# A change to a kernel

A Trainium2 kernel in Tile for eight cores. Each change is traced through the code before it is run; then its result is given, and at the end why.

## The inputs

From the reference program:

~~~python
kernel_name = 'mk_xattn_ffn_d1_seqx_r2_6991c6'
~~~

The reference program's inputs, by name, type and shape, before any split over the cores:

~~~text
x: bfloat16 [4, 1024, 512]
ctx_1024: bfloat16 [4, 1024, 512]
L0_xattn_Wq: bfloat16 [512, 512]
L0_xattn_bq: bfloat16 [512]
L0_xattn_Wk: bfloat16 [512, 512]
L0_xattn_bk: bfloat16 [512]
L0_xattn_Wv: bfloat16 [512, 512]
L0_xattn_bv: bfloat16 [512]
L0_xattn_Wo: bfloat16 [512, 512]
L0_xattn_bo: bfloat16 [512]
L0_ffn_clip_x: bfloat16 [1]
L0_ffn_clip_down: bfloat16 [1]
L0_ffn_w_gate: bfloat16 [1408, 512]
L0_ffn_w_up: bfloat16 [1408, 512]
L0_ffn_w_down: bfloat16 [512, 1408]
~~~

## The kernel

This version passes the check below.

~~~python
import ml_dtypes
import numpy as np
import concourse.bass as bass
import concourse.tile as tile
from concourse import mybir
from concourse.libnrt import (
    PhysicalAddress,
    get_dma_mask_from_physical,
    logical_to_physical_core_id,
)
F32 = mybir.dt.float32
BF16 = mybir.dt.bfloat16
I8 = mybir.dt.int8
ALU = mybir.AluOpType
ACTF = mybir.ActivationFunctionType
AX = mybir.AxisListType
I32 = mybir.dt.int32
BIG = 1.0e25
ENG = mybir.EngineType
D = 512
H = 16
DH = 32
SCALE = DH ** -0.5
NI = 11
NPBF = ml_dtypes.bfloat16
def input_shard_spec():
    b = ("core_a", "core_b")
    e = ("core_a", "core_b", "hbm")
    return {
        "x": (b, None, None),
        "ctx_1024": (b, None, None),
        "L0_ffn_w_down": (e, None),
    }
def kernel(tc, ins, outs):
    nc = tc.nc
    out = outs[0]
    x, ctx = ins["x"], ins["ctx_1024"]
    group = [list(range(8))]
    def core_target(arm, rank):
        base = arm.logical - arm.logical % 8
        phys = logical_to_physical_core_id(base + rank, arm.node_id_4, trn_type="TRN2")
        pa = PhysicalAddress.from_phys(phys, node_id=arm.node_id_4)
        mask = get_dma_mask_from_physical(int(arm) % 128, phys)
        return pa, mask
    pid = nc.partition_id()
    par = pid % 2
    from contextlib import ExitStack
    with ExitStack() as es:
        sb = es.enter_context(tc.sbuf_pool(name="sb", bufs=1))
        dr = None
        def T(shape, dt, name, **kw):
            return sb.tile(shape, dt, name=name, **kw)
        kT_own = T([128, 4, 512], BF16, "kT_own")
        kT_par = T([128, 4, 512], BF16, "kT_par")
        v_own = T([128, 4, H, DH + 1], BF16, "v_own")
        v_par = T([128, 4, H, DH + 1], BF16, "v_par")
        wgu_all = T([128, 8, 3, 4, 128], BF16, "wgu_all")
        wd_all = T([128, 8, NI, 64], BF16, "wd_all")
        mx1_all = T([1, 8, 1], F32, "mx1_all")
        mx2_all = T([1, 8, 1], F32, "mx2_all")
        outg = [T([128, 8, 512], BF16, f"outg{t}") for t in range(4)]
        chunks = [(0, 0, 256), (0, 256, 512), (1, 0, 512), (2, 0, 512), (3, 0, 512)]
        cc = es.enter_context(
            tc.collective(
                replica_groups=group,
                shared_outs=[kT_par[:], v_par[:], wgu_all[:], wd_all[:], mx1_all[:], mx2_all[:]]
                + [o[:] for o in outg],
                sems=7 + len(chunks),
            )
        )
        s_k0, s_k1, s_v, s_wgu, s_wd, s_m1, s_m2, *s_out = cc.sems
        c_in = T([128, 4, D], BF16, "c_in")
        x_in = T([128, 4, D], BF16, "x_in")
        cv = ctx[0].rearrange("(s p h) d -> h p s d", h=2, p=128)
        xv = x[0].rearrange("(s p h) d -> h p s d", h=2, p=128)
        wts = {}
        def load_w(n, eng):
            w = T([128, 4, D], BF16, n, tag=n)
            eng.dma_start(out=w[:], in_=ins["L0_xattn_" + n][:, :].rearrange("(k p) n -> p k n", p=128))
            wts[n] = w
        id_d = nc.inline_tensor(np.eye(128, dtype=np.float32).astype(NPBF), name="id_tab")
        warm = T([128, 512], BF16, "warm")
        nc.vector.memset(warm[:], 0.0)
        with tc.manual_schedule(engines={ENG.SP, ENG.Activation}):
            idf_d = nc.inline_tensor(np.eye(128, dtype=np.float32), name="idf_tab")
            ident = T([128, 128], BF16, "ident")
            for arm in tc.SwitchCoreId([ENG.SP, ENG.Activation], n=512):
                hh = arm.logical % 2
                for src, dst in ((xv, x_in), (cv, c_in)):
                    for q0, eng in ((0, nc.sync), (2, nc.scalar)):
                        eng.dma_start(out=dst[:, q0 : q0 + 2], in_=src[hh, :, q0 : q0 + 2])
                    if src is xv:
                        nc.sync.dma_start(out=ident[:], in_=id_d[:, :])
            load_w("Wk", nc.scalar)
            bqT = T([128, 4], BF16, "bqT")
            bkT = T([128, 4], BF16, "bkT")
            nc.sync.dma_start(out=bkT[:], in_=ins["L0_xattn_bk"][:].rearrange("(g p) -> p g", p=128))
            nc.sync.dma_start(out=bqT[:], in_=ins["L0_xattn_bq"][:].rearrange("(g p) -> p g", p=128))
            load_w("Wq", nc.sync)
            load_w("Wv", nc.sync)
            bv_b = T([128, D], BF16, "bv_b")
            bo_b = T([128, D], BF16, "bo_b")
            nc.sync.dma_start(out=bv_b[:], in_=ins["L0_xattn_bv"][:].unsqueeze(0).broadcast_to([128, D]))
            wg_in = T([128, 3, D], BF16, "wg_in")
            wd_in = T([64, 128 * NI], BF16, "wd_in")
            for arm in tc.SwitchCoreId([ENG.SP], n=512):
                rk = arm.logical % 8
                r6 = rk % 6
                for m, n, r0 in ((0, "L0_ffn_w_gate", 128 * rk), (1, "L0_ffn_w_up", 128 * rk),
                                 (2, "L0_ffn_w_gate" if r6 < 3 else "L0_ffn_w_up", 1024 + 128 * (r6 % 3))):
                    nc.sync.dma_start(out=wg_in[:, m], in_=ins[n][r0 : r0 + 128, :])
            nc.sync.dma_start(out=wd_in[:], in_=ins["L0_ffn_w_down"][:, :])
            load_w("Wo", nc.sync)
            nc.sync.dma_start(out=bo_b[:], in_=ins["L0_xattn_bo"][:].unsqueeze(0).broadcast_to([128, D]))
            clipv = T([128, 2], BF16, "clipv")
            nc.sync.dma_start(out=clipv[:, 0:1], in_=ins["L0_ffn_clip_x"][:].unsqueeze(0).broadcast_to([128, 1]))
            nc.sync.dma_start(out=clipv[:, 1:2], in_=ins["L0_ffn_clip_down"][:].unsqueeze(0).broadcast_to([128, 1]))
            mk = np.zeros((2, 128, 2, 128), np.float32)
            for hh in range(2):
                for ti, kh in enumerate((hh, 1 - hh)):
                    kk = kh + 2 * np.arange(128)[:, None]
                    qq = hh + 2 * np.arange(128)[None, :]
                    mk[hh, :, ti, :] = (qq >= kk)
            mk_d = nc.inline_tensor(mk.reshape(2, 128, 256).astype(NPBF), name="mk_tab")
            mask = T([128, 2, 128], BF16, "mask")
            nc.sync.dma_start(
                out=mask[:].rearrange("p t q -> p (t q)"),
                in_=mk_d[:, :, :][bass.ds(par, 1)].rearrange("o p q -> (o p) q"),
            )
            identf = T([128, 128], F32, "identf")
            nc.sync.dma_start(out=identf[:], in_=idf_d[:, :])
        ones1 = T([1, 128], F32, "ones1")
        nc.vector.memset(ones1[:], 1.0)
        ones1b = T([1, 128], BF16, "ones1b")
        nc.vector.memset(ones1b[:], 1.0)
        onesp = T([128, 1], F32, "onesp")
        nc.vector.memset(onesp[:], 1.0)
        mhalf = T([128, 4], F32, "mhalf")
        nc.vector.memset(mhalf[:], -0.5)
        psA = ExitStack()
        psS = psA.enter_context(tc.psum_pool(name="psS", bufs=2))
        psN = psA.enter_context(tc.psum_pool(name="psN", bufs=2))
        psP = psA.enter_context(tc.psum_pool(name="psP", bufs=2))
        qp = es.enter_context(tc.sbuf_pool(name="qp", bufs=2))
        frA = ExitStack()
        pb = frA.enter_context(tc.sbuf_pool(name="pb", bufs=8))
        def pp(shape, dt):
            return psP.tile(shape, dt, name="pp", tag="pp")
        nacc = [0]
        def pa(shape, dt):
            nacc[0] += 1
            return pp(shape, dt) if nacc[0] % 2 else psN.tile(shape, dt, name="acc", tag="acc")
        def transp(src_blocks, dst, evac, alloc=None):
            pt = (alloc or pp)([128, 4, 128], BF16)
            for k, s in enumerate(src_blocks):
                nc.tensor.transpose(pt[:, k, :], s, ident[:])
            evac(dst, pt[:])
        def ev_dve(dst, src):
            nc.vector.tensor_copy(out=dst, in_=src)
        def ev_act(dst, src):
            nc.scalar.copy(out=dst, in_=src)
        def partner_send(dst, src, sem):
            for arm in tc.SwitchCoreId([ENG.Pool], n=512):
                r = arm.logical % 8
                pa, msk = core_target(arm, r ^ 1)
                cc.remote_dma(dst, src, remote_sem=sem, pid=pa.pnc, routing_id=pa.rid, dma_engine_mask=msk)
        def ln_rs(mv, rs, t0, nt, pfx):
            ve = T([128, 4], F32, pfx + f"_ve{t0}")
            nc.vector.tensor_scalar(out=ve[:, t0 : t0 + nt], in0=mv[:, t0 : t0 + nt, 1], scalar1=1e-5, scalar2=None, op0=ALU.add)
            nc.gpsimd.tensor_tensor(out=rs[:, t0 : t0 + nt], in0=ve[:, t0 : t0 + nt], in1=mhalf[:, t0 : t0 + nt], op=ALU.pow)
        cT = T([128, 4, 512], BF16, "cT")
        mv1 = T([128, 4, 2], F32, "mv1")
        rs1 = T([128, 4], F32, "rs1")
        st1 = T([128, 4, 6], F32, "st1")
        xn = T([128, 4, D], BF16, "xn")
        xnT = T([128, 4, 512], BF16, "xnT")
        qbd = T([128, 4, H, 128], BF16, "qbd")
        xres = T([128, 4, D], F32, "xres")
        bkf = T([128, 4], F32, "bkf")
        sig = T([128, 2], F32, "sig")
        kTs = (kT_own, kT_par)
        vs = (v_own, v_par)
        rd_all = T([128, 4, H], F32, "rd_all")
        x1 = xres
        st2 = T([128, 4, 6], F32, "st2")
        mv2 = T([128, 4, 2], F32, "mv2")
        rs2 = T([128, 4], F32, "rs2")
        xn2 = T([128, 4, D], BF16, "xn2", tag="Wv")
        xnT2 = T([128, 4, 512], BF16, "xnT2", tag="Wk")
        pm1 = T([128, 5], F32, "pm1")
        def k_proj(m):
            pk = pp([128, 512], F32) if m >= 2 else psS.tile([128, 512], F32, name="sc", tag="sc")
            for k in range(4):
                nc.tensor.matmul(pk[:], lhsT=wts["Wk"][:, k, 128 * m : 128 * m + 128], rhs=cT[:, k, :],
                                 start=(k == 0), stop=(k == 3))
            nc.scalar.activation(out=kT_own[:, m, :], in_=pk[:], func=ACTF.Identity, bias=bkf[:, m : m + 1])
        def k_send(m, sem):
            partner_send(kT_par[:, m : m + 2], kT_own[:, m : m + 2], sem)
            cc.wait_inc(sem, 16, acquire=[kT_par[:, m : m + 2]])
        def q_proj(m):
            pq = pp([128, 512], F32)
            for k in range(4):
                nc.tensor.matmul(pq[:], lhsT=wts["Wq"][:, k, 128 * m : 128 * m + 128], rhs=xnT[:, k, :],
                                 start=(k == 0), stop=(k == 3))
            qT = qp.tile([128, 4, 128], BF16, name="qT", tag="qT")
            nc.vector.tensor_scalar(out=qT[:], in0=pq[:].rearrange("p (t q) -> p t q", q=128), scalar1=bqT[:, m : m + 1],
                                    scalar2=None, op0=ALU.add)
            for j in range(4):
                r = slice(32 * j, 32 * j + 32)
                nc.vector.tensor_copy(out=qbd[r, :, 4 * m + j, :], in_=qT[r])
        def v_proj(t):
            pv_ = pp([128, 512], F32)
            for k in range(4):
                nc.tensor.matmul(pv_[:], lhsT=cT[:, k, 128 * t : 128 * t + 128], rhs=wts["Wv"][:, k, :],
                                 start=(k == 0), stop=(k == 3))
            nc.vector.tensor_tensor(out=v_own[:, t, :, 0:DH], in0=pv_[:].rearrange("p (h d) -> p h d", d=DH),
                                    in1=bv_b[:].rearrange("p (h d) -> p h d", d=DH), op=ALU.add)
        def v_send():
            partner_send(v_par[:], v_own[:], s_v)
            cc.wait_inc(s_v, 16, acquire=[v_par[:]])
        units = []
        for hf in range(2):
            units += [(s, g, s) for s in range(3) for g in (2 * hf, 2 * hf + 1)]
            units += [(3, g, s) for g in (2 * hf, 2 * hf + 1) for s in (3, 0, 1, 2)]
        NU = len(units)
        Ps, accs, a_t = {}, {}, {}
        def scores(i):
            qt, g, seg = units[i]
            sc = psS.tile([128, 2, 4, 128], F32, name="sc", tag="sc")
            for ti in range(2):
                nc.tensor.matmul(sc[:, ti], lhsT=kTs[ti][:, g, 128 * seg : 128 * seg + 128], rhs=qbd[:, qt, 4 * g : 4 * g + 4, :],
                                 start=True, stop=True)
            P = pb.tile([128, 2, 4, 128], BF16, name="P", tag="P")
            nc.scalar.activation(out=P[:], in_=sc[:], func=ACTF.Exp, scale=SCALE)
            if qt == 3 and seg == 3:
                nc.gpsimd.tensor_tensor(out=P[:], in0=P[:], in1=mask[:].unsqueeze(2).broadcast_to([128, 2, 4, 128]), op=ALU.mult)
            Ps[i] = P
        def pv(i):
            P = Ps.pop(i)
            qt, g, seg = units[i]
            first_seg = seg == (3 if qt == 3 else qt)
            last_seg = seg == (2 if qt == 3 else qt)
            hf = g // 2
            if g % 2 == 0 and first_seg:
                accs[0] = psN.tile([128, 8, DH + 1], F32, name="acc", tag="acc")
            acc = accs[0]
            for j in range(4):
                for ti in range(2):
                    nc.tensor.matmul(acc[:, 4 * (g % 2) + j, :], lhsT=P[:, ti, j, :], rhs=vs[ti][:, seg, 4 * g + j, :],
                                     start=(g % 2 == 0 and first_seg and j == 0 and ti == 0), stop=(last_seg and ti == 1),
                                     skip_group_check=True)
            if last_seg and g % 2 == 1:
                if hf == 0:
                    a_t[qt] = pb.tile([128, 512], BF16, name="a_t", tag="a_t", bufs=4)
                rd = rd_all[:, qt, 8 * hf : 8 * hf + 8]
                nc.vector.reciprocal(out=rd, in_=acc[:, :, DH])
                nc.vector.tensor_tensor(out=a_t[qt][:, 256 * hf : 256 * hf + 256].rearrange("p (h d) -> p h d", d=DH),
                                        in0=acc[:, :, 0:DH], in1=rd.unsqueeze(2).broadcast_to([128, 8, DH]), op=ALU.mult)
        aTs, po_ = {}, {}
        def o_a(t, k0=0, k1=4, on_act=False):
            if k0 == 0:
                aTs[t] = pb.tile([128, 4, 128], BF16, name="aT", tag="aT", bufs=3)
            pt = pp([128, 4, 128], BF16)
            for k in range(k0, k1):
                nc.tensor.transpose(pt[:, k, :], a_t[t][:, 128 * k : 128 * k + 128], ident[:])
            (ev_act if on_act else ev_dve)(aTs[t][:, k0:k1], pt[:, k0:k1])
        def o_mm(t, g0, g1, first):
            for g in range(g0, g1):
                nc.tensor.matmul(po_[t][:], lhsT=aTs[t][:, g, :], rhs=wts["Wo"][:, g, :], start=(first and g == 0), stop=(g == 3))
        def o_stats(t, src):
            nc.vector.bn_stats(out=st2[:, t, :], in_=src)
            nc.vector.bn_aggr(out=mv2[:, t, :], in_=st2[:, t, :])
            ln_rs(mv2, rs2, t, 1, "ln2")
        def o_b(t):
            po_[t] = pp([128, 512], F32)
            o_mm(t, 0, 4, True)
            nc.vector.tensor_tensor(out=x1[:, t, :], in0=po_[t][:], in1=xres[:, t, :], op=ALU.add)
            o_stats(t, x1[:, t, :])
        def o_c(t):
            nc.vector.tensor_scalar(out=xn2[:, t, :], in0=x1[:, t, :], scalar1=mv2[:, t, 0:1], scalar2=rs2[:, t : t + 1],
                                    op0=ALU.subtract, op1=ALU.mult)
            nc.vector.tensor_reduce(out=pm1[:, t : t + 1], in_=xn2[:, t, :], axis=AX.X, op=ALU.max, apply_absolute_value=True)
        def o_d(t):
            transp([xn2[:, t, 128 * k : 128 * k + 128] for k in range(4)], xnT2[:, :, 128 * t : 128 * t + 128], ev_dve)
        mxw = T([128, 3], F32, "mxw")
        scw = T([128, 3], F32, "scw")
        inw = T([128, 3], F32, "inw")
        w8 = T([128, 3, D], I8, "w8")
        wq = T([128, 3, D], BF16, "wq")
        own_gu = T([128, 3, 4, 128], BF16, "wgu_own")
        mxd = T([64, 1], F32, "mxd")
        scd = T([64, 1], F32, "scd")
        ind = T([64, 1], F32, "ind")
        wd8 = T([64, 128 * NI], I8, "wd8")
        wdq = T([64, 128 * NI], BF16, "wdq")
        own_d = T([128, NI, 64], BF16, "wd_own")
        def gu_max(m):
            nc.vector.tensor_reduce(out=mxw[:, m : m + 1], in_=wg_in[:, m], axis=AX.X, op=ALU.max, apply_absolute_value=True)
        def gu_scale():
            nc.vector.tensor_scalar(out=scw[:], in0=mxw[:], scalar1=1.0 / 127.0, scalar2=None, op0=ALU.mult)
            nc.vector.reciprocal(out=inw[:], in_=scw[:])
        def gu_quant(m):
            nc.vector.tensor_scalar(out=w8[:, m], in0=wg_in[:, m], scalar1=inw[:, m : m + 1], scalar2=None, op0=ALU.mult)
            nc.vector.tensor_scalar(out=wq[:, m], in0=w8[:, m], scalar1=scw[:, m : m + 1], scalar2=None, op0=ALU.mult)
        def gu_tr(m):
            transp([wq[:, m, 128 * k : 128 * k + 128] for k in range(4)], own_gu[:, m], ev_dve)
        def gu_send():
            inc = cc.remote_dma_broadcast_einops(
                wgu_all[:].rearrange("p r m k c -> p r (m k c)"), own_gu[:].rearrange("p m k c -> p (m k c)"),
                remote_sem=s_wgu, repeat="R p c -> S p R c")
            cc.wait_inc(s_wgu, inc, acquire=[wgu_all[:]])
        def d_quant():
            nc.vector.tensor_reduce(out=mxd[:], in_=wd_in[:], axis=AX.X, op=ALU.max, apply_absolute_value=True)
            nc.vector.tensor_scalar(out=scd[:], in0=mxd[:], scalar1=1.0 / 127.0, scalar2=None, op0=ALU.mult)
            nc.vector.reciprocal(out=ind[:], in_=scd[:])
            nc.vector.tensor_scalar(out=wd8[:], in0=wd_in[:], scalar1=ind[:], scalar2=None, op0=ALU.mult)
            nc.vector.tensor_scalar(out=wdq[:], in0=wd8[:], scalar1=scd[:], scalar2=None, op0=ALU.mult)
        def d_tr():
            for t0, n in ((0, 8), (8, 3)):
                pt = pp([128, 8, 64], BF16)
                for i in range(n):
                    t = t0 + i
                    nc.tensor.transpose(pt[:, i, :], wdq[:, 128 * t : 128 * t + 128], ident[0:64, 0:64])
                nc.vector.tensor_copy(out=own_d[:, t0 : t0 + n, :], in_=pt[:, 0:n, :])
        def d_send():
            inc = cc.remote_dma_broadcast_einops(
                wd_all[:].rearrange("p r t c -> p r (t c)"), own_d[:].rearrange("p t c -> p (t c)"),
                remote_sem=s_wd, repeat="R p c -> S p R c")
            cc.wait_inc(s_wd, inc, acquire=[wd_all[:]])
        def clip_scales():
            nc.scalar.activation(out=sig[:], in_=clipv[:], func=ACTF.Exp, scale=-1.0)
            nc.vector.tensor_scalar(out=sig[:], in0=sig[:], scalar1=1.0, scalar2=None, op0=ALU.add)
            nc.vector.reciprocal(out=sig[:], in_=sig[:])
            nc.vector.tensor_scalar(out=sig[:], in0=sig[:], scalar1=1.0 / 127.0, scalar2=None, op0=ALU.mult)
        def warm_pe(n):
            pw = pp([128, 512], F32)
            for _ in range(n):
                nc.tensor.matmul(pw[:], lhsT=warm[:, 0:128], rhs=warm[:], start=True, stop=True)
        gmin = T([128, 1], F32, "gmin")
        gsum = T([128, 1], F32, "gsum")
        gok = T([128, 1], F32, "gok")
        unsafe = T([1, 1], I32, "unsafe")
        def guard_flags():
            flat = rd_all[:].rearrange("p t h -> p (t h)")
            nc.vector.tensor_reduce(out=gmin[:], in_=flat, axis=AX.X, op=ALU.min)
            nc.vector.tensor_reduce(out=gsum[:], in_=flat, axis=AX.X, op=ALU.add)
            nc.vector.tensor_scalar(out=gok[:], in0=gmin[:], scalar1=1.0 / BIG, scalar2=None, op0=ALU.is_gt)
            nc.vector.scalar_tensor_tensor(out=gok[:], in0=gsum[:], scalar=BIG, in1=gok[:], op0=ALU.is_lt, op1=ALU.mult)
        def guard_count():
            pc = pp([1, 1], F32)
            nc.tensor.matmul(pc[:], lhsT=onesp[:], rhs=gok[:], start=True, stop=True)
            nc.vector.tensor_scalar(out=unsafe[:], in0=pc[:], scalar1=127.5, scalar2=None, op0=ALU.is_lt)
        def redo_attention():
            mT = pb.tile([128, 2, 128], F32, name="mT", tag="mT", bufs=1)
            pt = pp([128, 2, 128], BF16)
            for ti in range(2):
                nc.tensor.transpose(pt[:, ti, :], mask[:, ti, :], ident[:])
            nc.vector.tensor_scalar(out=mT[:], in0=pt[:], scalar1=1.0, scalar2=1.0e30, op0=ALU.subtract, op1=ALU.mult)
            a_f = pb.tile([128, 4, 512], BF16, name="a_f", tag="a_f", bufs=1)
            with tc.For_i(0, H, 1) as h:
                for qt in range(4):
                    segs = (0, 1, 2, 3) if qt == 3 else (qt,)
                    n = len(segs)
                    ps = psS.tile([128, 4, 2, 128], F32, name="sc", tag="sc")
                    for si, seg in enumerate(segs):
                        for ti in range(2):
                            nc.tensor.matmul(
                                ps[:, si, ti, :],
                                lhsT=qbd[:, qt, bass.ds(h, 1), :].rearrange("p o q -> p (o q)"),
                                rhs=kTs[ti][:, bass.ds(h // 4, 1), 128 * seg : 128 * seg + 128].rearrange("p o q -> p (o q)"),
                                start=True, stop=True)
                    if qt == 3:
                        nc.vector.tensor_tensor(out=ps[:, 3], in0=ps[:, 3], in1=mT[:], op=ALU.add)
                    sm = pb.tile([128, 4], F32, name="sm", tag="sm", bufs=2)
                    nc.vector.tensor_reduce(out=sm[:, 0:1], in_=ps[:, 0:n], axis=AX.XYZ, op=ALU.max)
                    nc.vector.tensor_scalar(out=sm[:, 1:2], in0=sm[:, 0:1], scalar1=-SCALE, scalar2=None, op0=ALU.mult)
                    Pq = pb.tile([128, 4, 2, 128], BF16, name="P", tag="P")
                    nc.scalar.activation(out=Pq[:, 0:n], in_=ps[:, 0:n], func=ACTF.Exp, bias=sm[:, 1:2], scale=SCALE,
                                         accum_out=sm[:, 2:3])
                    nc.vector.reciprocal(out=sm[:, 3:4], in_=sm[:, 2:3])
                    pT = pp([128, 4, 2, 128], BF16)
                    for si in range(n):
                        for ti in range(2):
                            nc.tensor.transpose(pT[:, si, ti, :], Pq[:, si, ti, :], ident[:])
                    PT = pb.tile([128, 4, 2, 128], BF16, name="P", tag="P")
                    nc.vector.tensor_copy(out=PT[:, 0:n], in_=pT[:, 0:n])
                    acc = psN.tile([128, DH], F32, name="acc", tag="acc")
                    for si, seg in enumerate(segs):
                        for ti in range(2):
                            nc.tensor.matmul(acc[:], lhsT=PT[:, si, ti, :],
                                             rhs=vs[ti][:, seg, bass.ds(h, 1), 0:DH].rearrange("p o d -> p (o d)"),
                                             start=(si == 0 and ti == 0), stop=(si == n - 1 and ti == 1))
                    nc.vector.tensor_scalar(out=a_f[:, qt, bass.ds(h * DH, DH)], in0=acc[:], scalar1=sm[:, 3:4], scalar2=None,
                                            op0=ALU.mult)
            with tc.For_i(0, 4, 1) as qv:
                def at(ap):
                    return ap[:, bass.ds(qv, 1)].rearrange("p o d -> p (o d)")
                aT = pb.tile([128, 4, 128], BF16, name="aT", tag="aT", bufs=3)
                transp([a_f[:, bass.ds(qv, 1), 128 * k : 128 * k + 128].rearrange("p o d -> p (o d)") for k in range(4)],
                       aT[:], ev_act)
                po = pp([128, 512], F32)
                nc.tensor.matmul(po[:], lhsT=ident[:], rhs=at(x_in), start=True, stop=False)
                nc.tensor.matmul(po[:], lhsT=ones1b[:], rhs=bo_b[0:1, :], start=False, stop=False)
                for g in range(4):
                    nc.tensor.matmul(po[:], lhsT=aT[:, g, :], rhs=wts["Wo"][:, g, :], start=False, stop=(g == 3))
                nc.scalar.copy(out=at(x1), in_=po[:])
                st = pb.tile([128, 12], F32, name="st", tag="st", bufs=1)
                nc.vector.bn_stats(out=st[:, 0:6], in_=po[:])
                nc.vector.bn_aggr(out=st[:, 6:8], in_=st[:, 0:6])
                nc.vector.tensor_scalar(out=st[:, 8:9], in0=st[:, 7:8], scalar1=1e-5, scalar2=None, op0=ALU.add)
                nc.gpsimd.tensor_tensor(out=st[:, 9:10], in0=st[:, 8:9], in1=mhalf[:, 0:1], op=ALU.pow)
                nc.vector.tensor_scalar(out=at(xn2), in0=po[:], scalar1=st[:, 6:7], scalar2=st[:, 9:10],
                                        op0=ALU.subtract, op1=ALU.mult)
                nc.vector.tensor_reduce(out=pm1[:, bass.ds(qv, 1)], in_=at(xn2), axis=AX.X, op=ALU.max,
                                        apply_absolute_value=True)
                transp([xn2[:, bass.ds(qv, 1), 128 * k : 128 * k + 128].rearrange("p o d -> p (o d)") for k in range(4)],
                       xnT2[:, :, bass.ds(qv * 128, 128)], ev_act)
        with tc.manual_schedule(engines={ENG.PE, ENG.Activation, ENG.DVE, ENG.Pool}):
            warm_pe(14)
            nc.gpsimd.memset(qbd[:, :, 0:4, :], 0.0)
            nc.gpsimd.memset(qbd[:, :, 4:8, :], 0.0)
            nc.gpsimd.memset(v_own[:, :, :, DH : DH + 1], 1.0)
            for t0 in (0, 2):
                for t in range(t0, t0 + 2):
                    nc.vector.bn_stats(out=st1[:, t, :], in_=x_in[:, t, :])
                for t in range(t0, t0 + 2):
                    nc.vector.bn_aggr(out=mv1[:, t, :], in_=st1[:, t, :])
                ln_rs(mv1, rs1, t0, 2, "ln1")
            nc.gpsimd.tensor_copy(out=bkf[:], in_=bkT[:])
            def x_norm(t):
                nc.vector.tensor_scalar(out=xn[:, t, :], in0=x_in[:, t, :], scalar1=mv1[:, t, 0:1], scalar2=rs1[:, t : t + 1],
                                        op0=ALU.subtract, op1=ALU.mult)
            def x_tr(t, ev):
                transp([xn[:, t, 128 * k : 128 * k + 128] for k in range(4)], xnT[:, :, 128 * t : 128 * t + 128], ev, pa)
            x_norm(0)
            x_norm(1)
            for t in range(4):
                transp([c_in[:, t, 128 * k : 128 * k + 128] for k in range(4)], cT[:, :, 128 * t : 128 * t + 128],
                       ev_dve if t % 2 else ev_act, pa)
            x_norm(2)
            x_norm(3)
            x_tr(0, ev_act)
            x_tr(1, ev_dve)
            k_proj(0)
            x_tr(2, ev_act)
            x_tr(3, ev_dve)
            k_proj(1)
            k_send(0, s_k0)
            nc.gpsimd.memset(qbd[:, :, 8:12, :], 0.0)
            nc.gpsimd.memset(qbd[:, :, 12:16, :], 0.0)
            q_proj(0)
            q_proj(1)
            def x_res(t):
                nc.gpsimd.tensor_tensor(out=xres[:, t, :], in0=x_in[:, t, :], in1=bo_b[:], op=ALU.add)
            v_proj(0)
            after = {
                0: [lambda: v_proj(1)],
                1: [lambda: v_proj(2), lambda: gu_max(0)],
                2: [lambda: v_proj(3), v_send, lambda: gu_max(1), lambda: gu_max(2), gu_scale],
                3: [lambda: k_proj(2), lambda: gu_quant(0)],
                4: [lambda: k_proj(3), lambda: k_send(2, s_k1), lambda: gu_quant(1)],
                5: [lambda: q_proj(2), lambda: gu_quant(2)],
                6: [lambda: q_proj(3)],
                7: [lambda: gu_tr(0)],
                8: [lambda: gu_tr(1)],
                9: [lambda: gu_tr(2), gu_send, clip_scales],
                10: [lambda: x_res(0), lambda: x_res(1), lambda: x_res(2)],
                11: [d_quant],
                15: [d_tr, d_send],
            }
            after.update({
                19: [lambda: o_a(0, on_act=True)],
                21: [lambda: o_b(0), lambda: o_a(1, on_act=True)],
                23: [lambda: o_b(1), lambda: o_a(2, on_act=True), lambda: o_c(0)],
                25: [lambda: o_b(2), lambda: o_d(0), lambda: o_c(1)],
                26: [lambda: o_a(3, 0, 2)],
                27: [lambda: o_c(2)],
            })
            npv = 0
            for i in range(NU):
                scores(i)
                lag = 7 if i < 7 else max(3, 7 - (i - 6))
                while npv < i - lag + 1:
                    pv(npv)
                    npv += 1
                for f in after.get(i, []):
                    f()
            while npv < NU:
                pv(npv)
                npv += 1
            sg1 = T([1, 2, 128], F32, "sg1")
            for m in range(2):
                nc.vector.tensor_copy(out=sg1[:, m], in_=sig[0:1, m : m + 1].broadcast_to([1, 128]))
            po = po_[3] = pp([128, 512], F32)
            nc.tensor.matmul(po[:], lhsT=ident[:], rhs=x_in[:, 3, :], start=True, stop=False)
            nc.tensor.matmul(po[:], lhsT=ones1b[:], rhs=bo_b[0:1, :], start=False, stop=False)
            o_mm(3, 0, 2, False)
            o_a(3, 2, 4)
            guard_flags()
            loc3 = T([128, 1], F32, "loc3")
            nc.vector.tensor_reduce(out=loc3[:], in_=pm1[:, 0:3], axis=AX.X, op=ALU.max)
            o_mm(3, 2, 4, False)
            nc.scalar.copy(out=x1[:, 3, :], in_=po[:])
            o_stats(3, po[:])
            o_d(1)
            guard_count()
            o_d(2)
            dx = T([128, 512], F32, "dx", tag="cT")
            dmax = T([128, 1], F32, "dmax")
            loc = T([128, 1], F32, "m1_loc")
            nc.vector.tensor_scalar(out=dx[:], in0=x1[:, 3, :], scalar1=mv2[:, 3, 0:1], scalar2=None, op0=ALU.subtract)
            nc.vector.tensor_reduce(out=dmax[:], in_=dx[:], axis=AX.X, op=ALU.max, apply_absolute_value=True)
            nc.vector.tensor_scalar(out=loc[:], in0=dmax[:], scalar1=rs2[:, 3:4], scalar2=loc3[:], op0=ALU.mult, op1=ALU.max)
            snd1 = T([1, 1], F32, "snd1")
            def part_max(loc, snd, mk_ps):
                pt = mk_ps([1, 128], F32)
                nc.tensor.transpose(pt[:], loc[:], identf[:])
                nc.vector.tensor_reduce(out=snd[:], in_=pt[:], axis=AX.X, op=ALU.max)
            warm_pe(2)
            part_max(loc, snd1, pp)
            nc.vector.tensor_scalar(out=xn2[:, 3, :], in0=dx[:], scalar1=rs2[:, 3:4], scalar2=None, op0=ALU.mult)
            transp([xn2[:, 3, 128 * k : 128 * k + 128] for k in range(4)], xnT2[:, :, 384:512], ev_act)
            bad = nc.values_load(unsafe[0:1, 0:1], min_val=0, max_val=1)
            with tc.If(bad > 0):
                redo_attention()
                nc.vector.tensor_reduce(out=loc[:], in_=pm1[:, 0:4], axis=AX.X, op=ALU.max)
                part_max(loc, snd1, pp)
            def exchange(snd, allbuf, sem, pfx, mk_ps, sg1, fill):
                inc = cc.remote_dma_broadcast_einops(allbuf[:], snd[:], remote_sem=sem, repeat="R p c -> S p R c")
                cc.wait_inc(sem, inc, acquire=[allbuf[:]])
                fill()
                pb_ = mk_ps([128, 8], F32)
                nc.tensor.matmul(pb_[:], lhsT=sg1, rhs=allbuf[:].rearrange("p r c -> p (r c)"), start=True, stop=True)
                gm = T([128, 1], F32, pfx + "_gm")
                nc.vector.tensor_reduce(out=gm[:], in_=pb_[:], axis=AX.X, op=ALU.max)
                return gm
            scr = T([128, 1], F32, "scr")
            nc.scalar.activation(out=scr[:], in_=mhalf[:, 0:1], func=ACTF.Silu)
            s1 = exchange(snd1, mx1_all, s_m1, "m1", pp, sg1[:, 0], lambda: warm_pe(3))
            i1 = T([128, 1], F32, "i1")
            nc.vector.reciprocal(out=i1[:], in_=s1[:])
            xq8 = T([128, 4, 512], I8, "xq8")
            xqT = T([128, 4, 512], BF16, "xqT", tag="Wq")
            for k in (1, 3):
                nc.scalar.activation(out=xq8[:, k], in_=xnT2[:, k], func=ACTF.Copy, scale=i1[:])
            for k in (0, 1, 2, 3):
                if k % 2 == 0:
                    nc.vector.tensor_scalar(out=xq8[:, k], in0=xnT2[:, k], scalar1=i1[:], scalar2=None, op0=ALU.mult)
                nc.vector.tensor_copy(out=xqT[:, k], in_=xq8[:, k])
        psA.close()
        frA.close()
        psB = es.enter_context(tc.psum_pool(name="psB", bufs=1))
        gp = es.enter_context(tc.sbuf_pool(name="gp", bufs=3))
        hT = gp.tile([128, NI, 512], BF16, name="hT", bufs=1)
        pm2 = T([128, NI], F32, "pm2")
        nb = 0
        def bank(shape, name):
            nonlocal nb
            nb += 1
            return psB.tile(shape, F32, name=f"{name}{nb}", tag=f"b{(nb - 1) % 7}")
        def mxbank(shape, dt):
            return psB.tile(shape, dt, name="mx", tag="mx")
        def wtile(m, k, t):
            if t < 8:
                return wgu_all[:, t, m, k, :]
            return wgu_all[:, t - 8 + 3 * m, 2, k, :]
        def ffn_act(t, pg, pu):
            sg = gp.tile([128, 512], F32, name="sg", tag="sg")
            nc.scalar.activation(out=sg[:], in_=pg[:], func=ACTF.Silu, scale=s1[:])
            nc.vector.tensor_tensor(out=hT[:, t, :], in0=pu[:], in1=sg[:], op=ALU.mult)
            nc.vector.tensor_reduce(out=pm2[:, t : t + 1], in_=hT[:, t, :], axis=AX.X, op=ALU.max, apply_absolute_value=True)
        with tc.manual_schedule(engines={ENG.PE, ENG.Activation, ENG.DVE}):
            for ts in ((0, 1),) + tuple((t,) for t in range(2, NI)):
                banks = {(t, m): bank([128, 512], "pgu") for t in ts for m in range(2)}
                if len(ts) > 1:
                    order = [(k, t, m) for k in range(4) for t in ts for m in range(2)]
                else:
                    order = [(k, t, m) for t in ts for m in range(2) for k in range(4)]
                for k, t, m in order:
                    nc.tensor.matmul(banks[t, m][:], lhsT=wtile(m, k, t), rhs=xqT[:, k, :], start=(k == 0), stop=(k == 3))
                for t in ts:
                    ffn_act(t, banks[t, 0], banks[t, 1])
            def warm_b(n):
                pw = mxbank([128, 512], F32)
                for _ in range(n):
                    nc.tensor.matmul(pw[:], lhsT=warm[:, 0:128], rhs=warm[:], start=True, stop=True)
            loc2 = T([128, 1], F32, "loc2")
            snd2 = T([1, 1], F32, "snd2")
            nc.vector.tensor_reduce(out=loc2[:], in_=pm2[:], axis=AX.X, op=ALU.max)
            part_max(loc2, snd2, mxbank)
            u2 = exchange(snd2, mx2_all, s_m2, "m2", mxbank, sg1[:, 1], lambda: warm_b(5))
            warm_b(3)
            s2 = T([128, 1], F32, "s2")
            i2 = T([128, 1], F32, "i2")
            nc.vector.reciprocal(out=i2[:], in_=u2[:])
            nc.vector.tensor_tensor(out=s2[:], in0=u2[:], in1=s1[:], op=ALU.mult)
        ov = out[:, :, :].rearrange("b (s p h) d -> s p b h d", h=2, p=128)
        for ci, (q, n0, n1) in enumerate(chunks):
            qs = slice(128 * q, 128 * q + 128)
            if n0 == 0:
                h8 = gp.tile([128, NI, 128], I8, name="h8", tag="h8")
                for a, b, on_act in ((0, 6, False), (6, NI, True)) if q == 0 else ((0, NI, True),):
                    if on_act:
                        nc.scalar.activation(out=h8[:, a:b], in_=hT[:, a:b, qs], func=ACTF.Copy, scale=i2[:])
                    else:
                        nc.vector.tensor_scalar(out=h8[:, a:b], in0=hT[:, a:b, qs], scalar1=i2[:], scalar2=None, op0=ALU.mult)
                    nc.vector.tensor_copy(out=hT[:, a:b, qs], in_=h8[:, a:b])
                ot = gp.tile([128, 512], BF16, name="ot", tag="ot", bufs=4)
            pd = bank([128, 512], "pd")
            for t in range(NI):
                nc.tensor.matmul(pd[:, 0 : n1 - n0], lhsT=hT[:, t, qs], rhs=wd_all[:, n0 // 64 : n1 // 64, t, :],
                                 start=(t == 0), stop=(t == NI - 1))
            nc.vector.scalar_tensor_tensor(out=ot[:, n0:n1], in0=pd[:, 0 : n1 - n0], scalar=s2[:], in1=x1[:, q, n0:n1],
                                           op0=ALU.mult, op1=ALU.add)
            for arm in tc.SwitchCoreId([ENG.Pool, ENG.SP], n=512):
                r = arm.logical % 8
                if r == 0:
                    nc.sync.dma_start(out=ov[q][:, 0, 0, n0:n1], in_=ot[:, n0:n1])
                    cc.wait_inc(s_out[ci], 80, acquire=[outg[q][:, :, n0:n1]])
                    if n1 - n0 == 512:
                        nc.sync.dma_start(out=ov[q][:, 1:4].rearrange("p b h d -> p b (h d)"),
                                          in_=outg[q][:, 2:8].rearrange("p (b h) d -> p b (h d)", h=2))
                    else:
                        for b in range(1, 4):
                            nc.sync.dma_start(out=ov[q][:, b, :, n0:n1], in_=outg[q][:, 2 * b : 2 * b + 2, n0:n1])
                    nc.sync.dma_start(out=ov[q][:, 0, 1, n0:n1], in_=outg[q][:, 1, n0:n1])
                else:
                    pa, msk = core_target(arm, 0)
                    cc.remote_dma(outg[q][:, r, n0:n1], ot[:, n0:n1], remote_sem=s_out[ci], pid=pa.pnc, routing_id=pa.rid,
                                  dma_engine_mask=msk)
~~~

## The check

Each version is built for the chip and then run in the instruction-level simulator with its race detector on. The run must end, and the outputs must be finite and agree with the reference within bounds. A version can fail by a data race, a semaphore race, a deadlock, NaN or inf, wrong values, a read of memory that it has not written, or a refusal by the build. The simulator fills memory that was never written with NaN and refuses most reads of bytes that still belong to an earlier tile. Tile gives a tile its slot at its first write; tiles of one tag take their slots in the order in which the code first writes them, while other ready work may be reordered; a deadlock over slots is found when the kernel is built.

## Change 1, to the kernel above

~~~diff
--- before.py
+++ after.py
@@ -59,7 +59,7 @@
         mx1_all = T([1, 8, 1], F32, "mx1_all")
         mx2_all = T([1, 8, 1], F32, "mx2_all")
         outg = [T([128, 8, 512], BF16, f"outg{t}") for t in range(4)]
-        chunks = [(0, 0, 256), (0, 256, 512), (1, 0, 512), (2, 0, 512), (3, 0, 512)]
+        chunks = [(q, n0, n0 + 256) for q in range(4) for n0 in (0, 256)]
         cc = es.enter_context(
             tc.collective(
                 replica_groups=group,
@@ -259,7 +259,7 @@
         aTs, po_ = {}, {}
         def o_a(t, k0=0, k1=4, on_act=False):
             if k0 == 0:
-                aTs[t] = pb.tile([128, 4, 128], BF16, name="aT", tag="aT", bufs=3)
+                aTs[t] = pb.tile([128, 4, 128], BF16, name="aT", tag="aT", bufs=4)
             pt = pp([128, 4, 128], BF16)
             for k in range(k0, k1):
                 nc.tensor.transpose(pt[:, k, :], a_t[t][:, 128 * k : 128 * k + 128], ident[:])
@@ -277,11 +277,12 @@
             nc.vector.tensor_tensor(out=x1[:, t, :], in0=po_[t][:], in1=xres[:, t, :], op=ALU.add)
             o_stats(t, x1[:, t, :])
         def o_c(t):
-            nc.vector.tensor_scalar(out=xn2[:, t, :], in0=x1[:, t, :], scalar1=mv2[:, t, 0:1], scalar2=rs2[:, t : t + 1],
+            nc.gpsimd.tensor_scalar(out=xn2[:, t, :], in0=x1[:, t, :], scalar1=mv2[:, t, 0:1], scalar2=rs2[:, t : t + 1],
                                     op0=ALU.subtract, op1=ALU.mult)
+        def o_m(t):
             nc.vector.tensor_reduce(out=pm1[:, t : t + 1], in_=xn2[:, t, :], axis=AX.X, op=ALU.max, apply_absolute_value=True)
         def o_d(t):
-            transp([xn2[:, t, 128 * k : 128 * k + 128] for k in range(4)], xnT2[:, :, 128 * t : 128 * t + 128], ev_dve)
+            transp([xn2[:, t, 128 * k : 128 * k + 128] for k in range(4)], xnT2[:, :, 128 * t : 128 * t + 128], ev_act)
         mxw = T([128, 3], F32, "mxw")
         scw = T([128, 3], F32, "scw")
         inw = T([128, 3], F32, "inw")
@@ -327,11 +328,14 @@
                 wd_all[:].rearrange("p r t c -> p r (t c)"), own_d[:].rearrange("p t c -> p (t c)"),
                 remote_sem=s_wd, repeat="R p c -> S p R c")
             cc.wait_inc(s_wd, inc, acquire=[wd_all[:]])
+        sg1 = T([1, 2, 128], F32, "sg1")
         def clip_scales():
             nc.scalar.activation(out=sig[:], in_=clipv[:], func=ACTF.Exp, scale=-1.0)
             nc.vector.tensor_scalar(out=sig[:], in0=sig[:], scalar1=1.0, scalar2=None, op0=ALU.add)
             nc.vector.reciprocal(out=sig[:], in_=sig[:])
             nc.vector.tensor_scalar(out=sig[:], in0=sig[:], scalar1=1.0 / 127.0, scalar2=None, op0=ALU.mult)
+            for m in range(2):
+                nc.gpsimd.tensor_copy(out=sg1[:, m], in_=sig[0:1, m : m + 1].broadcast_to([1, 128]))
         def warm_pe(n):
             pw = pp([128, 512], F32)
             for _ in range(n):
@@ -395,7 +399,7 @@
             with tc.For_i(0, 4, 1) as qv:
                 def at(ap):
                     return ap[:, bass.ds(qv, 1)].rearrange("p o d -> p (o d)")
-                aT = pb.tile([128, 4, 128], BF16, name="aT", tag="aT", bufs=3)
+                aT = pb.tile([128, 4, 128], BF16, name="aT", tag="aT", bufs=4)
                 transp([a_f[:, bass.ds(qv, 1), 128 * k : 128 * k + 128].rearrange("p o d -> p (o d)") for k in range(4)],
                        aT[:], ev_act)
                 po = pp([128, 512], F32)
@@ -469,12 +473,12 @@
                 15: [d_tr, d_send],
             }
             after.update({
-                19: [lambda: o_a(0, on_act=True)],
-                21: [lambda: o_b(0), lambda: o_a(1, on_act=True)],
-                23: [lambda: o_b(1), lambda: o_a(2, on_act=True), lambda: o_c(0)],
-                25: [lambda: o_b(2), lambda: o_d(0), lambda: o_c(1)],
-                26: [lambda: o_a(3, 0, 2)],
-                27: [lambda: o_c(2)],
+                19: [lambda: o_a(0)],
+                20: [lambda: o_a(3, 0, 2)],
+                21: [lambda: o_b(0), lambda: o_a(1), lambda: o_c(0)],
+                23: [lambda: o_m(0), lambda: o_b(1), lambda: o_a(2), lambda: o_c(1)],
+                25: [lambda: o_m(1)],
+                27: [lambda: o_b(2), lambda: o_c(2)],
             })
             npv = 0
             for i in range(NU):
@@ -488,36 +492,34 @@
             while npv < NU:
                 pv(npv)
                 npv += 1
-            sg1 = T([1, 2, 128], F32, "sg1")
-            for m in range(2):
-                nc.vector.tensor_copy(out=sg1[:, m], in_=sig[0:1, m : m + 1].broadcast_to([1, 128]))
             po = po_[3] = pp([128, 512], F32)
             nc.tensor.matmul(po[:], lhsT=ident[:], rhs=x_in[:, 3, :], start=True, stop=False)
             nc.tensor.matmul(po[:], lhsT=ones1b[:], rhs=bo_b[0:1, :], start=False, stop=False)
             o_mm(3, 0, 2, False)
             o_a(3, 2, 4)
             guard_flags()
+            o_m(2)
+            o_mm(3, 2, 4, False)
+            for t in range(3):
+                o_d(t)
             loc3 = T([128, 1], F32, "loc3")
-            nc.vector.tensor_reduce(out=loc3[:], in_=pm1[:, 0:3], axis=AX.X, op=ALU.max)
-            o_mm(3, 2, 4, False)
-            nc.scalar.copy(out=x1[:, 3, :], in_=po[:])
             o_stats(3, po[:])
-            o_d(1)
-            guard_count()
-            o_d(2)
             dx = T([128, 512], F32, "dx", tag="cT")
             dmax = T([128, 1], F32, "dmax")
             loc = T([128, 1], F32, "m1_loc")
-            nc.vector.tensor_scalar(out=dx[:], in0=x1[:, 3, :], scalar1=mv2[:, 3, 0:1], scalar2=None, op0=ALU.subtract)
+            nc.vector.tensor_scalar(out=dx[:], in0=po[:], scalar1=mv2[:, 3, 0:1], scalar2=None, op0=ALU.subtract)
             nc.vector.tensor_reduce(out=dmax[:], in_=dx[:], axis=AX.X, op=ALU.max, apply_absolute_value=True)
+            nc.scalar.copy(out=x1[:, 3, :], in_=po[:])
+            nc.vector.tensor_reduce(out=loc3[:], in_=pm1[:, 0:3], axis=AX.X, op=ALU.max)
             nc.vector.tensor_scalar(out=loc[:], in0=dmax[:], scalar1=rs2[:, 3:4], scalar2=loc3[:], op0=ALU.mult, op1=ALU.max)
             snd1 = T([1, 1], F32, "snd1")
             def part_max(loc, snd, mk_ps):
                 pt = mk_ps([1, 128], F32)
                 nc.tensor.transpose(pt[:], loc[:], identf[:])
                 nc.vector.tensor_reduce(out=snd[:], in_=pt[:], axis=AX.X, op=ALU.max)
-            warm_pe(2)
+            warm_pe(5)
             part_max(loc, snd1, pp)
+            guard_count()
             nc.vector.tensor_scalar(out=xn2[:, 3, :], in0=dx[:], scalar1=rs2[:, 3:4], scalar2=None, op0=ALU.mult)
             transp([xn2[:, 3, 128 * k : 128 * k + 128] for k in range(4)], xnT2[:, :, 384:512], ev_act)
             bad = nc.values_load(unsafe[0:1, 0:1], min_val=0, max_val=1)
@@ -536,7 +538,8 @@
                 return gm
             scr = T([128, 1], F32, "scr")
             nc.scalar.activation(out=scr[:], in_=mhalf[:, 0:1], func=ACTF.Silu)
-            s1 = exchange(snd1, mx1_all, s_m1, "m1", pp, sg1[:, 0], lambda: warm_pe(3))
+            s1 = exchange(snd1, mx1_all, s_m1, "m1", pp, sg1[:, 0], lambda: warm_pe(8))
+            warm_pe(3)
             i1 = T([128, 1], F32, "i1")
             nc.vector.reciprocal(out=i1[:], in_=s1[:])
             xq8 = T([128, 4, 512], I8, "xq8")
@@ -552,7 +555,7 @@
         psB = es.enter_context(tc.psum_pool(name="psB", bufs=1))
         gp = es.enter_context(tc.sbuf_pool(name="gp", bufs=3))
         hT = gp.tile([128, NI, 512], BF16, name="hT", bufs=1)
-        pm2 = T([128, NI], F32, "pm2")
+        pm2 = T([128, NI + 1], F32, "pm2")
         nb = 0
         def bank(shape, name):
             nonlocal nb
@@ -564,11 +567,12 @@
             if t < 8:
                 return wgu_all[:, t, m, k, :]
             return wgu_all[:, t - 8 + 3 * m, 2, k, :]
-        def ffn_act(t, pg, pu):
+        def ffn_act(t, pg, pu, c0, c1):
             sg = gp.tile([128, 512], F32, name="sg", tag="sg")
-            nc.scalar.activation(out=sg[:], in_=pg[:], func=ACTF.Silu, scale=s1[:])
-            nc.vector.tensor_tensor(out=hT[:, t, :], in0=pu[:], in1=sg[:], op=ALU.mult)
-            nc.vector.tensor_reduce(out=pm2[:, t : t + 1], in_=hT[:, t, :], axis=AX.X, op=ALU.max, apply_absolute_value=True)
+            nc.scalar.activation(out=sg[:, c0:c1], in_=pg[:, c0:c1], func=ACTF.Silu, scale=s1[:])
+            nc.vector.tensor_tensor(out=hT[:, t, c0:c1], in0=pu[:, c0:c1], in1=sg[:, c0:c1], op=ALU.mult)
+            c = t + (1 if c0 else 0)
+            nc.vector.tensor_reduce(out=pm2[:, c : c + 1], in_=hT[:, t, c0:c1], axis=AX.X, op=ALU.max, apply_absolute_value=True)
         with tc.manual_schedule(engines={ENG.PE, ENG.Activation, ENG.DVE}):
             for ts in ((0, 1),) + tuple((t,) for t in range(2, NI)):
                 banks = {(t, m): bank([128, 512], "pgu") for t in ts for m in range(2)}
@@ -576,19 +580,22 @@
                     order = [(k, t, m) for k in range(4) for t in ts for m in range(2)]
                 else:
                     order = [(k, t, m) for t in ts for m in range(2) for k in range(4)]
-                for k, t, m in order:
-                    nc.tensor.matmul(banks[t, m][:], lhsT=wtile(m, k, t), rhs=xqT[:, k, :], start=(k == 0), stop=(k == 3))
-                for t in ts:
-                    ffn_act(t, banks[t, 0], banks[t, 1])
+                for c0, c1 in ((0, 256), (256, 512)) if t == NI - 1 else ((0, 512),):
+                    for k, t, m in order:
+                        nc.tensor.matmul(banks[t, m][:, c0:c1], lhsT=wtile(m, k, t), rhs=xqT[:, k, c0:c1], start=(k == 0),
+                                         stop=(k == 3))
+                    for t in ts:
+                        ffn_act(t, banks[t, 0], banks[t, 1], c0, c1)
             def warm_b(n):
                 pw = mxbank([128, 512], F32)
                 for _ in range(n):
                     nc.tensor.matmul(pw[:], lhsT=warm[:, 0:128], rhs=warm[:], start=True, stop=True)
             loc2 = T([128, 1], F32, "loc2")
             snd2 = T([1, 1], F32, "snd2")
+            warm_b(4)
             nc.vector.tensor_reduce(out=loc2[:], in_=pm2[:], axis=AX.X, op=ALU.max)
             part_max(loc2, snd2, mxbank)
-            u2 = exchange(snd2, mx2_all, s_m2, "m2", mxbank, sg1[:, 1], lambda: warm_b(5))
+            u2 = exchange(snd2, mx2_all, s_m2, "m2", mxbank, sg1[:, 1], lambda: warm_b(8))
             warm_b(3)
             s2 = T([128, 1], F32, "s2")
             i2 = T([128, 1], F32, "i2")
@@ -599,7 +606,7 @@
             qs = slice(128 * q, 128 * q + 128)
             if n0 == 0:
                 h8 = gp.tile([128, NI, 128], I8, name="h8", tag="h8")
-                for a, b, on_act in ((0, 6, False), (6, NI, True)) if q == 0 else ((0, NI, True),):
+                for a, b, on_act in ((0, 3, False), (3, 7, True), (7, NI, False)) if q == 0 else ((0, NI, True),):
                     if on_act:
                         nc.scalar.activation(out=h8[:, a:b], in_=hT[:, a:b, qs], func=ACTF.Copy, scale=i2[:])
                     else:
~~~

### Trace

1. The hunks in order.
 - `chunks`: eight 256-wide chunks instead of five, hence `sems` 15 and eight `s_out`.
 - `aT` bufs 3 to 4, in `o_a` and in `redo_attention`.
 - `o_c` moves to GpSimd; its max becomes `o_m`; `o_d` evacuates on ScalarE.
 - `sg1` is made earlier and filled on GpSimd inside `clip_scales`.
 - The `after` table is reordered.
 - The tail of attention: three `o_d` before the reads of `po`, `dx` read from `po`, `guard_count` later, `warm_pe` counts changed.
 - `warm_pe(8)` inside the first exchange and `warm_pe(3)` after it.
 - `pm2` grows from 11 to 12 columns; `ffn_act` takes a column range.
 - The gate/up loop may split the last tile; more `warm_b`.
 - `h8` is quantized in three pieces for q 0.

2. Chunks. Are the semaphores and shapes consistent? `sems=7 + len(chunks)` is 15, and seven names leave eight for `s_out`. Each chunk has its own semaphore, waited at 80. The earlier list used 80 for both the 256-wide chunk 0 and the 512-wide chunk 2, so the total there did not depend on width; senders, target and masks are unaltered. With n1 - n0 = 256 the else branch runs: `ov[q][:, b, :, n0:n1]` is [128, 2, 256], as is `outg[q][:, 2 * b : 2 * b + 2, n0:n1]`. `ot` is made at n0 = 0 for each of four q, with bufs 4. `pd` uses 256 of 512 columns, within one bank. The shapes agree.

3. `after` order. Is `a_t` complete before each `o_a`? Units 0 to 13 are half 0, with tile 3 on 6 to 13; half 1 has tile 0 on 14, 15, tile 1 on 16, 17, tile 2 on 18, 19 and tile 3 on 20 to 27. From i = 10 on the lag is 3, so `pv` has issued through i - 3 by the hooks of i. At 19 that is 16, past 15 for `o_a(0)`. At 20 it is 17, past 13 for the first two blocks of tile 3. At 21, 18 covers 17; at 23, 20 covers 19. Four `aT` tiles are first written in order 0, 3, 1, 2 and four slots exist, so tile 3's long life blocks nobody.

4. `o_c` on GpSimd. Legal and ordered? `x1`, `mv2`, `rs2` and `xn2` are all SBUF; the Trainium skill's PSUM page bars only PSUM operands there. `o_c(0)` follows `o_b(0)` at 21, whose `o_stats` writes `mv2` and `rs2`; `o_m(0)` follows at 23. `o_b(1)` and `o_c(1)` are at 23, `o_m(1)` at 25, `o_b(2)` and `o_c(2)` at 27, `o_m(2)` after the loop. So `pm1[:, 0:3]` is complete before `loc3`. `xn2` sits on tag `Wv`, whose last reader `v_proj(3)` is at i = 2. Data dependencies through tiles get Tile's semaphores.

5. `sg1`. `clip_scales` at i = 9 writes `sig` first, then GpSimd copies both [1, 128] rows from SBUF. The exchanges read `sg1[:, 0]` and `sg1[:, 1]` much later. The removed vector copies were the only former writers, and both halves are replaced.

6. Tail and `pp` slots. Could `po` hold a slot that `o_d` needs? `pp` has two slots. `po` takes one; `o_a(3, 2, 4)` uses the other and its `ev_dve` releases it without touching `po`. `o_d(0)`, `o_d(1)`, `o_d(2)` can take that other slot in turn, each released by `ev_act`; Tile allocates from a free pool. `po` is finished by `o_mm(3, 2, 4, False)`, issued before the `o_d` calls. Then `o_stats`, `dx` and the ScalarE copy read it. No cycle appears under free-pool allocation. A `dx` read of PSUM has just one tensor input from PSUM, which is legal for VectorE.

7. `guard_count` still precedes `values_load(unsafe...)`. `snd1` is produced before, and rewritten inside the `If`. `loc3` is read by `loc` after its reduce. The warm matmuls write scratch `pp` tiles that nobody reads. These places are in order.

8. The split loop. The condition is in `for c0, c1 in ((0, 256), (256, 512)) if t == NI - 1 else ((0, 512),):`. Which `t` does it test? The `t` in the `banks` comprehension and in the `order` comprehensions is local to them. The plain name is the function's `t`, evaluated once, before `for k, t, m in order` assigns it.
 - First trip, ts = (0, 1): the last plain loop in this scope was `for t in range(3): o_d(t)`, leaving t = 2. 2 is not 10; the range is (0, 512). Afterwards `for t in ts` leaves t = 1.
 - ts = (2,): tested t = 1, one range; t ends at 2.
 - ts = (6,): tested t = 5, one range; t ends at 6.
 - ts = (10,), the last: tested t = 9, not 10. One range (0, 512); t ends at 10 and the loop is over.
 The split is therefore never taken.

9. Which columns of `pm2` are written? In `ffn_act`, `c = t + (1 if c0 else 0)`. With c0 always 0, c runs 0 to 10. `pm2 = T([128, NI + 1], F32, "pm2")` has columns 0 to 11. Does anything else write column 11? There is no memset of `pm2` and no other writer; `hT` is a separate tile. Then `nc.vector.tensor_reduce(out=loc2[:], in_=pm2[:], ...)` reads all 12 columns, 4 bytes per partition of which were never written. This happens on every core and every schedule.

10. The remaining places. In (0, 512) the matmuls and `hT` cover the full width, so `hT` itself is whole. `warm_b(4)` uses the single `mx` slot, which its own matmuls free before `part_max`. For q 0 the pieces 0:3, 3:7 and 7:11 cover all 11 tiles of `h8`. Nothing here comes earlier than step 9.

11. Weighing. The certain fault is the stale loop variable: column 11 of `pm2` stays unwritten and is consumed by the `loc2` reduce. The cause and first event is the read of unwritten bytes. The only rival, the `pp` slots of step 6, closes on the free pool. The forecast is a failure by reading memory never written.

Verdict before the run: it reads memory that it has not written, or goes out of bounds (chance of passing: 3 in 100).

### Result

The version read memory that it had not written, or went out of bounds.

~~~text
concourse.bass_interp.WorkerFailure: Worker process crashed during simulation: 1 (exit code 1), 2 (exit code 1), 3 (exit code 1), 4 (exit code 1), 5 (exit code 1), 6 (exit code 1), 7 (exit code 1), 8 (exit code 1)
Worker 1 raised RuntimeError: Attempt to read data for sbuf tensor pm2_6834 (id: 146) accessed memory that's partially uninitialized
(The other workers' errors are in this exception's `raised`, and on stderr.)
~~~

## Trying a fix

Steps 8 and 9 found this. The partially uninitialized `pm2_6834` (id 146) that Worker 1 names is `pm2`, with column 11 unwritten because the range header tests the preceding loop's `t`. The test must use the current `ts`; a memset of `pm2` would leave the split dead.

~~~diff
--- before.py
+++ after.py
@@ -581,5 +581,5 @@
                 else:
                     order = [(k, t, m) for t in ts for m in range(2) for k in range(4)]
-                for c0, c1 in ((0, 256), (256, 512)) if t == NI - 1 else ((0, 512),):
+                for c0, c1 in ((0, 256), (256, 512)) if ts[-1] == NI - 1 else ((0, 512),):
                     for k, t, m in order:
                         nc.tensor.matmul(banks[t, m][:, c0:c1], lhsT=wtile(m, k, t), rhs=xqT[:, k, c0:c1], start=(k == 0),
~~~

Only `ts = (10,)` now splits. Its halves write `pm2` columns 10 and 11, so the `loc2` reduce finds all 12 written. The second half's `start` clears bits in a bank whose first group is complete, and its columns are disjoint. Two `sg` tiles fit the three slots. The remaining risk is in what the crash hid: the second exchange, the three `h8` pieces and the eight output chunks, all of which trace as consistent. Chance of passing: 90 in 100.

The patched version passed the check.

The run confirms that the split now runs and that the `loc2` reduce reads written columns; the patched version was not run on a chip. The patch cures the fault and gives up no part of the change. Both halves of tile 10 keep the same two banks, so Tile makes the second half's matmuls in a bank wait for the first half's read of it. The printed code shows no other place to mend.

## Why change 1 failed

The deciding rule is Python's scoping, read in the code: the iterable of a `for`, its conditional included, is evaluated before the body runs, and a comprehension's `t` stays local. A test there sees what an earlier plain loop left. Before the change `pm2` had 11 columns, and `ffn_act` wrote one for each of the 11 tiles, so no column depended on a branch.

A chip is exposed too (not run): the stale word enters the maximum and passes through `snd2` and `u2` into `i2` and `s2`. A large one coarsens the quantization, while a small or negative one would do nothing.

The trace in hindsight. The forecast before the run was right, and steps 8 and 9 decided it.

Step 2 accepts 80 because the earlier list used it for both widths; the printed lines do not derive 80 from the seven senders, so that close rests on parity. Step 6 rests on the free pool. The failing run reached the simulator, and a deadlock over slots is found at the build, so that run already settles step 6. It stopped at `pm2`, ahead of the output waits, so it does not settle the 80 of step 2; the patched version keeps both as they stand and passes the check.

To carry over. When a change adds a condition on a loop variable ahead of the loop that binds it, list the value it holds at each trip; where a reduced buffer gained a column for that branch, check that the branch is actually taken.
